# A change to a kernel

A Trainium2 kernel in Tile for eight cores. Each change is traced through the code before it is run; then its result is given, and at the end why.

## The inputs

From the reference program:

~~~python
kernel_name = 'mk_conv_preact_d2_conv_nchw256_4bc721'
~~~

The reference program's inputs, by name, type and shape, before any split over the cores:

~~~text
x: bfloat16 [8, 256, 64, 64]
L0_conv_w_qkv: bfloat16 [768, 256, 1, 1]
L0_conv_w_dw: bfloat16 [768, 1, 5, 5]
L0_conv_w_pw: bfloat16 [768, 8, 1, 1]
L0_conv_w_proj: bfloat16 [256, 512, 1, 1]
L1_conv_weight: bfloat16 [256, 256, 3, 3]
L1_conv_bias: bfloat16 [256]
~~~

## The kernel

This version passes the check below.

~~~python
import numpy as np
import ml_dtypes
import concourse.bass as bass
from concourse import mybir
from concourse.libnrt import PhysicalAddress
from concourse.replica_groups import get_dma_mask_from_physical, logical_to_physical_core_id
BF = mybir.dt.bfloat16
F16 = mybir.dt.float16
F32 = mybir.dt.float32
ALU = mybir.AluOpType
ACTF = mybir.ActivationFunctionType
E = mybir.EngineType
GN_EPS = 1e-5
ATT_EPS = 1e-15
POOLY = (2, 5)
def input_shard_spec():
    return {"x": (("core_a", "core_b", "hbm"), None, None, None)}
def _constants():
    p = np.arange(128)
    parts = []
    offs = {}
    def put(name, a):
        full = np.zeros((128, a.shape[1]), np.float32)
        full[: a.shape[0]] = a
        offs[name] = (sum(q.shape[1] for q in parts), a.shape[1])
        parts.append(full)
    put("ident", np.eye(128))
    gA = (p // 64) * 8 + p % 8
    put("mask1", (gA[:, None] == gA[None, :]).astype(np.float32))
    put("mask2", ((p[:, None] // 32 == p[None, :] // 32) & (p[:, None] % 4 == p[None, :] % 4)).astype(np.float32))
    put("sel2", (p[:, None] // 4 == np.arange(32)[None, :]).astype(np.float32))
    c64 = np.arange(64)
    put("selA", (c64[None, :] % 16 == gA[:, None]).astype(np.float32))
    put("selB", (c64[None, :] % 16 == p[:, None] // 8).astype(np.float32))
    for kind, g in enumerate((gA, p // 8)):
        for par in range(2):
            put(f"bc{kind}{par}", (p[:, None] % 32 == 16 * par + g[None, :]).astype(np.float32))
    q = np.arange(64)
    e = [((q[:, None] == q[None, :] // 8) & (q[None, :] % 8 == d)).astype(np.float32) for d in range(8)]
    s = [(q[:, None] == 8 * o + q[None, :] // 8).astype(np.float32) for o in range(8)]
    c2 = np.concatenate(e + s, 1).astype(ml_dtypes.bfloat16)
    cb = np.concatenate(parts, 1).astype(ml_dtypes.bfloat16)
    g8 = (p[:, None] // 8 == p[None, :] // 8).astype(np.float32) / 8
    s2 = (p[:, None] // 4 == np.arange(32)[None, :]).astype(np.float32)
    cf = np.concatenate([g8, s2], 1).astype(np.float32)
    return cb, offs, cf, c2
def kernel(tc, ins, outs):
    nc = tc.nc
    x, out = ins["x"], outs[0]
    wq_d, wd_d, wp_d = ins["L0_conv_w_qkv"], ins["L0_conv_w_dw"], ins["L0_conv_w_pw"]
    wj_d, w3_d, b3_d = ins["L0_conv_w_proj"], ins["L1_conv_weight"], ins["L1_conv_bias"]
    cb, offs, cf, c2 = _constants()
    cb_d = nc.inline_tensor(cb, name="cbf16")
    cf_d = nc.inline_tensor(cf, name="cf32")
    c2_d = nc.inline_tensor(c2, name="c2bf16")
    I32 = mybir.dt.int32
    alt = [0]
    def evac(o, i, relu=False, eng=None):
        if eng is None:
            alt[0] += 1
            eng = "v" if alt[0] % 2 else "s"
        if eng == "v":
            if relu:
                nc.vector.tensor_scalar(o, i, 0.0, None, ALU.max)
            else:
                nc.vector.tensor_copy(o, i)
        else:
            nc.scalar.activation(o, i, ACTF.Relu if relu else ACTF.Copy)
    keep = tc.sbuf_pool(name="keep", bufs=1)
    with keep as kp:
        CB = kp.tile([128, cb.shape[1]], BF, name="CB")
        CF = kp.tile([128, cf.shape[1]], F32, name="CF")
        xt = kp.tile([128, 2, 64, 64], BF, name="xt")
        W3 = kp.tile([128, 2, 9, 256], F16, name="W3")
        bias = kp.tile([128, 2], F32, name="bias")
        b16 = kp.tile([128, 2], BF, name="b16")
        WX = kp.tile([128, 4, 256], BF, name="WX")
        WPA = kp.tile([128, 2, 256], BF, name="WPA")
        WPB = kp.tile([128, 8, 256], BF, name="WPB")
        DEN = kp.tile([128, 4, 2, 32], BF, name="DEN")
        epsA = kp.tile([128, 1], F32, name="epsA")
        st1 = kp.tile([128, 2, 5, 6], F32, name="st1")
        sa1 = kp.tile([128, 2, 2], F32, name="sa1")
        mv1 = kp.tile([128, 2, 2], F32, name="mv1")
        st2 = kp.tile([128, 2, 2, 8], F32, name="st2")
        def C(name):
            o, w = offs[name]
            return CB[:, o:o + w]
        def xload(eng, kt, hf):
            eng.dma_start(out=xt[:, kt, hf * 16:(hf + 1) * 16, :], in_=x[0, kt * 128:(kt + 1) * 128, hf * 16:(hf + 1) * 16, :])
        for kt, hf in ((0, 0), (0, 3), (0, 2), (0, 1), (1, 0), (1, 3), (1, 2), (1, 1)):
            xload(nc.sync, kt, hf)
        nc.vector.memset(epsA[:], ATT_EPS)
        nc.gpsimd.memset(DEN[:], 0.0)
        G1 = CF[:, 0:128]
        G4K = kp.tile([128, 128], F32, name="G4K")[:]
        def group_norm_affine(ps, w, sums, tag, n):
            nc.tensor.matmul(ps, lhsT=w, rhs=sums, start=True, stop=True)
            sm = kp.tile([128, 12], F32, name=f"sm{tag}")
            t, v, y, nm = (sm[:, 2 * i:2 * i + n] for i in (2, 3, 4, 5))
            g = sm[:, 0:2 * n]
            nc.vector.tensor_copy(g, ps)
            nc.vector.tensor_tensor(t, g[:, 0:n], g[:, 0:n], ALU.mult)
            nc.vector.scalar_tensor_tensor(v, g[:, n:2 * n], GN_EPS, t, ALU.add, ALU.subtract)
            nc.vector.tensor_scalar(v, v, GN_EPS, None, ALU.max)
            nc.vector.tensor_scalar(y.bitcast(I32), v.bitcast(I32), 1, None, ALU.logical_shift_right)
            nc.vector.tensor_scalar(y.bitcast(I32), y.bitcast(I32), -1, 0x5F375A86, ALU.mult, ALU.add)
            for _ in range(2):
                nc.vector.tensor_tensor(t, y, y, ALU.mult)
                nc.vector.scalar_tensor_tensor(t, t, -0.5, v, ALU.mult, ALU.mult)
                nc.vector.scalar_tensor_tensor(y, t, 1.5, y, ALU.add, ALU.mult)
            return g[:, 0:n], y, nm
        cwp = tc.sbuf_pool(name="cw", bufs=1, side="right")
        cw = cwp.__enter__()
        with tc.sbuf_pool(name="ph1", bufs=1) as p1, tc.sbuf_pool(name="big", bufs=10) as bg, \
                tc.psum_pool(name="ps", bufs=1) as pp:
            def pa(name):
                return pp.tile([128, 2, 512], F32, name=name, tag="pa", bufs=2)
            def pb(name, dt=F32):
                return pp.tile([128, 512 if dt == F32 else 1024], dt, name=name, tag="pb", bufs=4)
            def big(name, shape, dt=BF):
                return bg.tile(shape, dt, name=name, tag="big")
            WqT = cw.tile([128, 2, 6, 128], BF, name="WqT")
            WT = cw.tile([128, 48, 5, 8, 4], BF, name="WT")
            D = [cw.tile([128, 8, 8, 68], BF, name=f"D{i}") for i in range(4)]
            w3n = p1.tile([128, 256, 9], BF, name="w3n")
            dwT = cw.tile([128, 48, 5, 4], BF, name="dwT")
            pwT = cw.tile([128, 48, 8], BF, name="pwT")
            S = {}
            blocks = [(0, 0), (0, 1), (1, 0), (2, 0), (1, 1), (2, 1)]
            for b in blocks:
                S[b] = big(f"S{b[0]}{b[1]}", [128, 8, 8, 68])
            X = big("X", [128, 4386])
            Y = big("Y", [128, 4386])
            wqn = X[:, 0:1536].rearrange("p (t i) -> p t i", t=6)
            dw8 = X[0:8, 1536:3936].rearrange("p (s g e) -> p s g e", s=3, g=32)
            wjb = Y[:, 0:2048].rearrange("p (t f r) -> p t f r", t=2, r=4)
            CB2 = Y[0:64, 2048:3072].rearrange("p (t f) -> p t f", f=64)
            pwn = Y[0:32, 3072:3264]
            pT = Y[0:64, 3264:3360].rearrange("p (s g) -> p s g", s=3)
            wjn = Y[:, 3360:4384].rearrange("p (t f) -> p t f", t=2)
            Q = {}
            def midx(s, h):
                return s * 2 + h
            nc.gpsimd.dma_start(out=CB[:, 0:128], in_=cb_d[:, 0:128])
            nc.gpsimd.dma_start(out=CF[:], in_=cf_d[:, :])
            nc.sync.dma_start(out=wqn, in_=wq_d[:, :, 0, 0].rearrange("(t p) i -> p t i", p=128))
            nc.sync.dma_start(out=pwn, in_=wp_d[:, :, 0, 0].rearrange("(g f) c -> g (f c)", f=24))
            nc.sync.dma_start(out=CB2, in_=c2_d[:, :].rearrange("p (t f) -> p t f", f=64))
            dw5 = wd_d[:, 0, :, :].rearrange("(g s c) a b -> s c g (a b)", s=3, c=8)
            for s in range(3):
                nc.sync.dma_start(out=dw8[:, s], in_=dw5[s])
            nc.sync.dma_start(out=CB[:, 128:], in_=cb_d[:, 128:])
            nc.sync.dma_start(out=wjn, in_=wj_d[:, :, 0, 0].rearrange("(t p) f -> p t f", p=128))
            nc.sync.dma_start(out=b16[:], in_=b3_d[:].rearrange("(t p) -> p t", p=128))
            w3v = w3_d[:].rearrange("(t p) i a b -> t p (i a b)", p=128)
            nc.sync.dma_start(out=w3n[:].rearrange("p i a -> p (i a)"), in_=w3v[0])
            for b in blocks:
                v = S[b][:].rearrange("p r k x -> p (r k) x")
                nc.gpsimd.memset(v[:, :, 0:2], 0.0)
                nc.gpsimd.memset(v[:, :, 66:68], 0.0)
            for i, t in enumerate(D):
                nc.gpsimd.memset(t[:, :, 7 * (i % 2), :], 0.0)
            sink = p1.tile([128, 1536], BF, name="sink")[:]
            nc.gpsimd.tensor_scalar(G4K, G1, 1.0 / 4096, None, ALU.mult)
            order = tc.manual_schedule(engines={E.Activation, E.DVE, E.PE, E.SP})
            order.__enter__()
            nc.scalar.activation(sink[:, 0:1], epsA[:], ACTF.Ln)
            for kt in range(2):
                xin = xt[:, kt, 40:64, :].rearrange("p a b -> p (a b)")
                nc.scalar.activation(sink[:], xin, ACTF.Copy, scale=1.0 / 4096, accum_out=sa1[:, 0, kt:kt + 1])
                nc.scalar.activation(sink[:], xin, ACTF.Square, scale=1.0 / 64, accum_out=sa1[:, 1, kt:kt + 1])
            for (kt, c) in ((0, 0), (0, 1), (0, 2), (0, 3), (0, 4), (1, 0), (1, 1), (1, 4), (1, 2), (1, 3)):
                nc.vector.bn_stats(st1[:, kt, c, :], xt[:, kt, c * 8:(c + 1) * 8, :].rearrange("p a b -> p (a b)"))
                if (kt, c) == (1, 2):
                    nc.vector.bn_aggr(mv1[:, :, 0], st1[:, 0].rearrange("p a b -> p (a b)"))
            nc.vector.bn_aggr(mv1[:, :, 1], st1[:, 1].rearrange("p a b -> p (a b)"))
            msq = kp.tile([128, 2], F32, name="msq")
            nc.vector.tensor_tensor(msq[:], mv1[:, 0, :], mv1[:, 0, :], ALU.mult)
            nc.vector.tensor_tensor(mv1[:, 1, :], mv1[:, 1, :], msq[:], ALU.add)
            sums1 = kp.tile([128, 4], F32, name="sums1")
            nc.vector.scalar_tensor_tensor(sums1[:], mv1[:].rearrange("p a k -> p (a k)"), 5.0 / 8, sa1[:].rearrange("p a k -> p (a k)"), ALU.mult, ALU.add)
            ps1 = pb("gnps")
            mu, rs, nm = group_norm_affine(ps1[:, 0:4], G1, sums1[:], "1", 2)
            xn = [big(f"xn{kt}", [128, 8, 8, 64]) for kt in range(2)]
            for rp in range(4):
                for kt in range(2):
                    xv = xt[:, kt].rearrange("p (k r) x -> p k (r x)", r=8)[:, :, rp * 128:(rp + 1) * 128]
                    nc.vector.tensor_scalar(xn[kt][:].rearrange("p k r x -> p k (r x)")[:, :, rp * 128:(rp + 1) * 128], xv, mu[:, kt:kt + 1], rs[:, kt:kt + 1], ALU.subtract, ALU.mult)
            for kt in range(2):
                t = pb("tq", BF)
                for ti in range(6):
                    nc.tensor.transpose(t[:, ti * 128:(ti + 1) * 128], wqn[:, ti, kt * 128:(kt + 1) * 128], C("ident"))
                v = t[:, 0:768].rearrange("p (g q s c) -> p s g c q", g=4, q=8, s=3)
                w = WqT[:, kt].rearrange("p m (g c q) -> p (m g) c q", g=2, c=8)
                for s in range(3):
                    evac(w[:, s * 4:s * 4 + 4], v[:, s], eng="s")
            def qkv(s, h, eng=None):
                m = midx(s, h)
                for rp in range(4):
                    if rp % 2 == 0:
                        t2 = pa("qk")
                        ts = [t2[:, 0, :], t2[:, 1, :]]
                    else:
                        ts = [pb("qk")[:] for r2 in range(2)]
                    for r2 in range(2):
                        for kt in range(2):
                            nc.tensor.matmul(ts[r2].rearrange("p (k x) -> p k x", k=8), lhsT=WqT[:, kt, m, :], rhs=xn[kt][:, :, 2 * rp + r2, :], start=(kt == 0), stop=(kt == 1))
                    if rp % 2 == 0:
                        evac(S[s, h][:, 2 * rp:2 * rp + 2, :, 2:66].rearrange("p r k x -> p (r k) x"), t2[:].rearrange("p r (k x) -> p (r k) x", k=8), eng=eng)
                    else:
                        for r2 in range(2):
                            evac(S[s, h][:, 2 * rp + r2, :, 2:66], ts[r2].rearrange("p (k x) -> p k x", k=8), eng=eng if r2 == 0 else None)
            qkv(0, 0, "s")
            t = pb("tpt", BF)
            for s in range(3):
                nc.tensor.transpose(t[0:64, s * 32:s * 32 + 32], pwn[:, s * 64:s * 64 + 64], C("ident")[0:32, 0:32])
            evac(pT.rearrange("p s g -> p (s g)"), t[0:64, 0:96], eng="s")
            t = pb("tpw")
            for o in range(8):
                for gp in range(2):
                    nc.tensor.matmul(t[gp * 64:gp * 64 + 64, o * 48:o * 48 + 48].rearrange("p (m q) -> p m q", q=8), lhsT=CB2[:, 8 + o, :], rhs=pT.rearrange("p s (h g q) -> p g (s h) q", h=2, g=2)[:, gp], start=True, stop=True)
            evac(pwT[:].rearrange("p i o -> p o i"), t[:, 0:384].rearrange("p (o i) -> p o i", o=8), eng="s")
            dwv = dw8.rearrange("p s (h g q) (a b) -> p g (s h) q a b", h=2, g=2, a=5)
            for ry in range(4):
                t = pb("tdw")
                for gp in range(2):
                    for dy in range(5):
                        nc.tensor.matmul(t[gp * 64:gp * 64 + 64, 0:240].rearrange("p (m q x) -> p m q x", m=6, q=8), lhsT=CB2[0:8, ry + dy, :], rhs=dwv[:, gp, :, :, dy, :], start=(dy == 0), stop=(dy == 4))
                evac(dwT[:, :, :, ry], t[:, 0:240].rearrange("p (i x) -> p i x", i=48), eng="s")
            for m0_ in (0, 16, 32):
                for dx in range(5):
                    nc.gpsimd.tensor_tensor(WT[:, m0_:m0_ + 16, dx, :, :], dwT[:, m0_:m0_ + 16, dx, None, :].to_broadcast([128, 16, 8, 4]), pwT[:, m0_:m0_ + 16, :, None].to_broadcast([128, 16, 8, 4]), ALU.mult)
            dq = [0]
            def relayout(s, h, pool=POOLY):
                ds = []
                sv = S[s, h][:].rearrange("p r k x -> p r (k x)")
                for cp in range(2):
                    d = D[dq[0] % 4]
                    dq[0] += 1
                    dv = d[:].rearrange("(i y) g k x -> y i g (k x)", y=8)
                    for yy in range(8):
                        eng = nc.gpsimd if yy in pool else nc.sync
                        if cp == 0:
                            src = sv[:, (yy - 2) % 8]
                            if yy >= 2:
                                eng.dma_start(out=dv[yy], in_=src)
                            else:
                                eng.dma_start(out=dv[yy][:, :, 68:544], in_=src[:, 0:476])
                        else:
                            src = sv[:, (yy + 2) % 8]
                            if yy < 6:
                                eng.dma_start(out=dv[yy], in_=src)
                            else:
                                eng.dma_start(out=dv[yy][:, :, 0:476], in_=src[:, 68:544])
                    ds.append(d)
                return ds
            DD = {}
            DD[0, 0] = relayout(0, 0, ())
            qkv(0, 1)
            DD[0, 1] = relayout(0, 1, ())
            qkv(1, 0)
            qkv(2, 0)
            order.__exit__(None, None, None)
            order = tc.manual_schedule(engines={E.PE, E.SP})
            order.__enter__()
            def proj_weights():
                for ot in range(2):
                    nc.gpsimd.tensor_copy(wjb[:, ot], wjn[:, ot, 256:512][:, :, None].to_broadcast([128, 256, 4]))
                for h in range(2):
                    t = pb("tj", BF)
                    for ot in range(2):
                        src = wjn[:, ot, h * 128:(h + 1) * 128].rearrange("p (g q e) -> p g e q", g=2, q=8)
                        wja = cw.tile([128, 2, 8, 8], BF, name="wja", bufs=2)
                        nc.gpsimd.tensor_copy(wja[:], src)
                        nc.tensor.transpose(t[:, ot * 128:(ot + 1) * 128], wja[:].rearrange("p g a b -> p (g a b)"), C("ident"))
                    evac(WPA[:, h, :], t[:, 0:256], eng="s")
                    yield
                for b2 in range(4):
                    t = pb("tj2", BF)
                    for b in range(2):
                        blk = 2 * b2 + b
                        h, gqh, gp = blk // 4, (blk // 2) % 2, blk % 2
                        for ot in range(2):
                            c0 = (16 * h + gp * 8 + gqh * 4) * 8
                            nc.tensor.transpose(t[:, (b * 2 + ot) * 128:(b * 2 + ot + 1) * 128], wjb[:, ot, c0:c0 + 32, :].rearrange("p a b -> p (a b)"), C("ident"))
                    evac(WPB[:, 2 * b2:2 * b2 + 2, :].rearrange("p b f -> p (b f)"), t[:, 0:512], eng="s")
                    yield
            A = {}
            def conv5(s, h, last=False):
                m = midx(s, h)
                a = big(f"A{s}{h}", [128, 4, 2, 512])
                A[s, h] = a
                for n in range(4):
                    cp, gqh = (n % 2, n // 2) if last else (n // 2, n % 2)
                    d = DD[s, h][cp]
                    if True:
                        t = pa("c5")
                        for dx in range(5):
                            for j in range(4):
                                for gp in range(2):
                                    nc.tensor.matmul(
                                        t[32 * j:32 * j + 32, gp, :].rearrange("p (k x) -> p k x", k=8),
                                        lhsT=WT[gp * 64:gp * 64 + 64, m * 8 + gqh * 4 + j, dx, :, :].rearrange("p o r -> p (o r)"),
                                        rhs=d[gp * 64:gp * 64 + 64, gqh * 4 + j, :, dx:dx + 64],
                                        start=(dx == 0), stop=(dx == 4))
                        evac(a[:, gqh * 2:gqh * 2 + 2, cp, :], t[:], relu=(s == 0))
                    yield
            def transposed(res, name, src_fn, relu, ones, n):
                w = 129 if ones else 128
                kt_ = big(name, [128, n, w])
                res.append(kt_)
                if ones:
                    nc.gpsimd.memset(kt_[:, :, 128:129], 1.0)
                for c0 in range(0, n, 8):
                    cn = min(8, n - c0)
                    t = pb("tt", BF)
                    for c in range(cn):
                        nc.tensor.transpose(t[:, c * 128:(c + 1) * 128], src_fn(c0 + c), C("ident"))
                    evac(kt_[:, c0:c0 + cn, 0:128], t[:, 0:cn * 128].rearrange("p (c f) -> p c f", f=128), relu=relu)
                    yield
            kcs = p1.tile([128, 16], F32, name="kcs")
            fold_bd = [p1.tile([128, 128], BF, name=f"bd{i}") for i in range(2)]
            fold_t1 = [p1.tile([128, 128], BF, name=f"t1{i}") for i in range(2)]
            def den_weights(i, sel, kc):
                for par in range(2):
                    nc.vector.tensor_scalar(DEN[:, i, par, 16 * par:16 * par + 16], C(sel)[:, 0:16], kc, None, ALU.mult)
            def attn_plain(h):
                def src(s):
                    v = S[s, h][:].rearrange("p r k x -> p (r k x)")
                    return lambda c: v[:, 128 * c:128 * c + 128]
                res = []
                yield from transposed(res, f"kT{h}", src(1), True, False, 34)
                yield from transposed(res, f"vT{h}", src(2), False, True, 34)
                kT, vT = res
                acc = pb("acc")
                for c in range(34):
                    nc.tensor.matmul(acc[:, 0:129], lhsT=kT[:, c, :], rhs=vT[:, c, 0:129], start=(c == 0), stop=(c == 33))
                bd, t1 = fold_bd[h], fold_t1[h]
                nc.vector.tensor_tensor(bd[:], acc[:, 0:128], C("mask1"), ALU.mult)
                kc = kcs[:, h:h + 1]
                nc.vector.tensor_copy(kc, acc[:, 128:129])
                den_weights(h, "selA", kc)
                yield
                t = pb("ft")
                nc.tensor.matmul(t[:, 0:128], lhsT=bd[:], rhs=C("ident"), start=True, stop=True)
                nc.scalar.activation(t1[:], t[:, 0:128], ACTF.Copy)
                yield
                t = pb("fw")
                nc.tensor.matmul(t[:, 0:256], lhsT=t1[:], rhs=WPA[:, h, :], start=True, stop=True)
                nc.scalar.activation(WX[:, h, :], t[:, 0:256], ACTF.Copy)
                yield
            AT = {}
            def agg_src(s, h):
                v = A[s, h][:].rearrange("p b c f -> p b (c f)")
                return lambda i: v[:, i // 8, (i % 8) * 128:(i % 8) * 128 + 128]
            def agg_k(h):
                AT[h] = []
                yield from transposed(AT[h], f"kTa{h}", agg_src(1, h), True, False, 32)
            def agg_v(h):
                yield from transposed(AT[h], f"vTa{h}", agg_src(2, h), False, True, 32)
            def agg_fold(h):
                kT, vT = AT[h]
                kq = pb("kq")
                bd = p1.tile([128, 4, 128], BF, name="bda", bufs=1)
                kc = kcs[:, 2 + h * 4:6 + h * 4]
                for b2 in range(2):
                    acc = pb("acc").rearrange("p (b f) -> p b f", b=2)
                    for b in range(2):
                        for c in range(8):
                            i = (2 * b2 + b) * 8 + c
                            nc.tensor.matmul(acc[:, b, 0:129], lhsT=kT[:, i, :], rhs=vT[:, i, 0:129], start=(c == 0), stop=(c == 7))
                    nc.vector.tensor_copy(kc[:, 2 * b2:2 * b2 + 2], acc[:, :, 128])
                    nc.vector.tensor_tensor(bd[:, 2 * b2:2 * b2 + 2], acc[:, :, 0:128], C("mask2")[:, None, :].to_broadcast([128, 2, 128]), ALU.mult)
                    yield
                for blk in range(4):
                    nc.tensor.matmul(kq[blk * 32:blk * 32 + 32, 0:1], lhsT=CF[:, 128:160], rhs=kc[:, blk:blk + 1], start=True, stop=True)
                t = pb("ft")
                for blk in range(4):
                    nc.tensor.matmul(t[:, blk * 32:blk * 32 + 32], lhsT=bd[:, blk], rhs=C("sel2"), start=True, stop=True)
                t1 = fold_t1[h]
                kd = kcs[:, 10 + h:11 + h]
                nc.vector.tensor_copy(kd, kq[:, 0:1])
                den_weights(2 + h, "selB", kd)
                nc.scalar.activation(t1[:], t[:, 0:128], ACTF.Copy)
                yield
                t = pb("fw")
                for blk in range(4):
                    nc.tensor.matmul(t[blk * 32:blk * 32 + 32, 0:256], lhsT=t1[:, blk * 32:blk * 32 + 32], rhs=WPB[:, h * 4 + blk, :], start=True, stop=True)
                nc.scalar.activation(WX[:, 2 + h, :], t[:, 0:256], ACTF.Copy)
                yield
            def q_back(h):
                Q[h] = big(f"Q{h}", [128, 8, 512])
                v = A[0, h][:].rearrange("(q y) b c f -> y b q c f", y=4)
                for blk in range(4):
                    for ry in range(4):
                        dst = Q[h][blk * 32:blk * 32 + 32, :, :].rearrange("p (c y) f -> y p c f", c=2)[ry]
                        (nc.sync if ry % 2 else nc.gpsimd).dma_start(out=dst, in_=v[ry, blk])
            def w3_prep(ot):
                for kt in range(2):
                    for t0, tn in ((0, 5), (5, 4)):
                        t = pb("t3", BF)
                        for tp in range(tn):
                            nc.tensor.transpose(t[:, tp * 128:(tp + 1) * 128], w3n[:, kt * 128:(kt + 1) * 128, t0 + tp], C("ident"))
                        nc.vector.tensor_scalar(W3[:, kt, t0:t0 + tn, ot * 128:(ot + 1) * 128], t[:, 0:tn * 128].rearrange("p (c f) -> p c f", f=128), 65504.0, -65504.0, ALU.min, ALU.max)
                        yield
            def attn_out_weights(i):
                h, kind = i % 2, i // 2
                q = [S[0, h][:, r, :, 2:66] if kind == 0 else Q[h][:, r, :].rearrange("p (k x) -> p k x", k=8) for r in range(8)]
                den = pb("den")
                for par in range(2):
                    for ct in range(4):
                        nc.tensor.matmul(den[32 * ct:32 * ct + 32, :].rearrange("p (k x) -> p k x", k=8), lhsT=DEN[:, i, par, :], rhs=q[2 * ct + par], start=(par == 0), stop=(par == 1))
                lnt = p1.tile([128, 512], F32, name="lnt", bufs=1)
                rec = p1.tile([128, 512], BF, name="rec", bufs=2)
                nc.scalar.activation(lnt[:], den[:], ACTF.Ln, bias=epsA[:, 0:1])
                nc.scalar.activation(rec[:], lnt[:], ACTF.Exp, scale=-1.0)
                if i == 2:
                    nc.scalar.activation(sink[:, 0:1], rec[:, 0:1], ACTF.Ln, bias=epsA[:, 0:1])
                yield
                yield
                yield
                for n, (par, ct) in enumerate((par, ct) for par in range(2) for ct in range(4)):
                    r = 2 * ct + par
                    t = pb("bc")
                    nc.tensor.matmul(t[:], lhsT=C(f"bc{kind}{par}")[32 * ct:32 * ct + 32], rhs=rec[32 * ct:32 * ct + 32, :], start=True, stop=True)
                    if ct % 2 or (i == 3 and ct == 2):
                        c = p1.tile([128, 512], BF, name="bcs", bufs=2)
                        nc.scalar.activation(c[:], t[:], ACTF.Copy)
                        nc.vector.tensor_tensor(q[r], c[:].rearrange("p (k x) -> p k x", k=8), q[r], ALU.mult)
                    else:
                        nc.vector.tensor_tensor(q[r], t[:].rearrange("p (k x) -> p k x", k=8), q[r], ALU.mult)
                    if n % 4 == 3 or (i < 3 and n % 2):
                        yield
            def relu_q(h):
                v = S[0, h][:].rearrange("p r k x -> p (r k x)")
                nc.vector.tensor_scalar(v, v, 0.0, None, ALU.max)
            def run(*gens):
                gens = list(gens)
                while gens:
                    gens = [g for g in gens if next(g, 0) != 0]
            def chain(*gens):
                for g in gens:
                    yield from g
            def some(g, n):
                for _ in range(n):
                    if next(g, 0) == 0:
                        return
                    yield
            qkv(1, 1)
            qkv(2, 1)
            run(conv5(0, 0), proj_weights())
            DD[1, 0] = relayout(1, 0)
            q_back(0)
            pl0 = attn_plain(0)
            run(conv5(0, 1), pl0)
            DD[2, 0] = relayout(2, 0)
            q_back(1)
            relu_q(0)
            pl1 = attn_plain(1)
            w30 = w3_prep(0)
            run(some(pl1, 5), w30)
            nc.sync.dma_start(out=w3n[:].rearrange("p i a -> p (i a)"), in_=w3v[1])
            ao0 = attn_out_weights(0)
            run(conv5(1, 0), some(pl1, 4), some(ao0, 4))
            DD[1, 1] = relayout(1, 1)
            run(conv5(2, 0), chain(pl1, agg_k(0)), ao0)
            DD[2, 1] = relayout(2, 1)
            relu_q(1)
            ao1 = attn_out_weights(1)
            run(agg_v(0), some(ao1, 1))
            run(conv5(1, 1), agg_fold(0), ao1)
            run(conv5(2, 1, last=True), agg_k(1), attn_out_weights(2))
            cwp.__exit__(None, None, None)
            xpp = tc.sbuf_pool(name="xpp", bufs=1, side="right", reuse_waits="tile")
            xp = xpp.__enter__().tile([128, 2, 66, 68], F16, name="xp")
            for kt in range(2):
                nc.gpsimd.memset(xp[:, kt, 0, :], 0.0)
                nc.gpsimd.memset(xp[:, kt, 65, :], 0.0)
                nc.gpsimd.memset(xp[:, kt, 1:65, 0:2], 0.0)
                nc.gpsimd.memset(xp[:, kt, 1:65, 66:68], 0.0)
            run(agg_v(1))
            w31 = w3_prep(1)
            run(agg_fold(1), some(w31, 2))
            rhs = [[S[0, 0][:, r, :, 2:66], S[0, 1][:, r, :, 2:66], Q[0][:, r, :], Q[1][:, r, :]] for r in range(8)]
            aow3 = attn_out_weights(3)
            PJ = {}
            def proj_mm(r, ot, i):
                if i == 0:
                    n = rows.index(r)
                    if n >= 4:
                        PJ[r, ot] = pb("pj")[:]
                    else:
                        if n % 2 == 0:
                            PJ[ot] = pa("pj")
                        PJ[r, ot] = PJ[ot][:, n % 2, :]
                t = PJ[r, ot]
                nc.tensor.matmul(t.rearrange("p (k x) -> p k x", k=8) if i < 2 else t, lhsT=WX[:, i, ot * 128:(ot + 1) * 128], rhs=rhs[r][i], start=(i == 0), stop=(i == 3))
            def proj_out(r, ot):
                t = PJ[r, ot]
                xv = xt[:, ot].rearrange("p (k r) x -> p r k x", r=8)[:, r]
                nc.vector.scalar_tensor_tensor(xv, t.rearrange("p (k x) -> p k x", k=8), 1.0, xv, ALU.mult, ALU.add, accum_out=st2[:, 0, ot, r:r + 1])
                nc.scalar.activation(sink[:, 0:512].rearrange("p (k x) -> p k x", k=8), xv, ACTF.Square, accum_out=st2[:, 1, ot, r:r + 1])
            def proj(r, ot):
                for i in range(4):
                    proj_mm(r, ot, i)
                proj_out(r, ot)
            fin = []
            def norm2(kt, ps2=None):
                sums2 = kp.tile([128, 2], F32, name=f"sums2{kt}")
                nc.vector.tensor_reduce(sums2[:], st2[:, :, kt, :], mybir.AxisListType.X, ALU.add)
                ps2 = pb("gnps2") if ps2 is None else ps2
                mu, rs, nm = group_norm_affine(ps2[:, 0:2], G4K, sums2[:], f"2{kt}", 1)
                def dve(r0, r1):
                    nc.vector.tensor_scalar(xp[:, kt, 1 + r0:1 + r1, 2:66], xt[:, kt, r0:r1, :], mu, rs, ALU.subtract, ALU.mult)
                dve(0, 9)
                dve(9, 17)
                def rest():
                    nc.vector.scalar_tensor_tensor(nm, mu, -1.0, rs, ALU.mult, ALU.mult)
                    dve(17, 33)
                    for r0, r1 in ((33, 49), (49, 64)):
                        nc.scalar.activation(xp[:, kt, 1 + r0:1 + r1, 2:66], xt[:, kt, r0:r1, :], ACTF.Identity, scale=rs, bias=nm)
                fin.append(rest)
            rows = (0, 2, 4, 6, 1, 3, 5, 7)
            def first_parts():
                for r in rows[:4]:
                    for i in range(3):
                        proj_mm(r, 0, i)
                    yield
            run(aow3, first_parts(), w31)
            for r in rows[:4]:
                proj_mm(r, 0, 3)
                proj_out(r, 0)
            for r in rows[4:]:
                proj(r, 0)
            order.__exit__(None, None, None)
            order = tc.manual_schedule(engines={E.PE, E.DVE})
            order.__enter__()
            for r in rows[:3]:
                for i in range(4):
                    proj_mm(r, 1, i)
            norm2(0)
            for r in rows[3:]:
                for i in range(4):
                    proj_mm(r, 1, i)
                proj_out(rows[rows.index(r) - 3], 1)
            for r in rows[5:]:
                proj_out(r, 1)
            fin[0]()
        with tc.sbuf_pool(name="ph2", bufs=1, reuse_waits="tile") as p2, tc.psum_pool(name="ps2", bufs=1, reuse_waits="tile") as pp:
            rc = p2.tile([128, 7, 8, 2, 512], BF, name="rc")
            ost = p2.tile([128, 8, 2, 512], BF, name="ost")
            units = [(c, 0, 2) for c in range(7)] + [(7, 0, 1), (7, 1, 2)]
            T = {}
            gn3 = pp.tile([128, 512], F32, name="gnps3")
            C3 = [pp.tile([128, 2, 512], F32, name=f"c3{i}") for i in range(3)]
            def conv3(u, kt):
                c, o0, o1 = units[u]
                if kt == 0:
                    T[u] = C3[(5 - u) % 3]
                for ot in range(o0, o1):
                    for tp in range(9):
                        dy, dx = tp // 3, tp % 3
                        nc.tensor.matmul(T[u][:, ot, :].rearrange("p (a b) -> p a b", a=8), lhsT=W3[:, kt, tp, ot * 128:(ot + 1) * 128], rhs=xp[:, kt, 8 * c + dy:8 * c + dy + 8, 1 + dx:65 + dx], start=(kt == 0 and tp == 0), stop=(kt == 1 and tp == 8))
            conv3(0, 0)
            norm2(1, gn3)
            fin[1]()
            conv3(1, 0)
            conv3(0, 1)
            order.__exit__(None, None, None)
            nc.vector.tensor_copy(bias[:], b16[:])
            with tc.collective(replica_groups=[list(range(8))], shared_outs=[rc[:]], sems=len(units)) as cc:
                for u, (c, o0, o1) in enumerate(units):
                    if u > 1:
                        conv3(u, 0)
                    if u > 0:
                        conv3(u, 1)
                    t = T[u]
                    q16 = p2.tile([128, 2, 512], F16, name="q16", bufs=2)
                    for ot in range(o0, o1):
                        nc.vector.tensor_scalar(q16[:, ot], t[:, ot], 65504.0, -65504.0, ALU.min, ALU.max)
                        nc.vector.scalar_tensor_tensor(ost[:, c, ot, :], q16[:, ot, :], bias[:, ot:ot + 1], xt[:, ot, 8 * c:8 * c + 8, :].rearrange("p a b -> p (a b)"), ALU.add, ALU.add)
                    for arm in tc.SwitchCoreId([E.Pool, E.SP]):
                        rank = arm.logical % 8
                        base = arm.logical - rank
                        if rank == 0:
                            if u == 0:
                                cc.wait_entry_barrier(synchronizes=[rc[:]])
                            tot = 0
                            for r in range(1, 8):
                                tp_ = logical_to_physical_core_id(base + r)
                                tot += bin(get_dma_mask_from_physical(tp_, arm.pa.phys)).count("1")
                            for ot in range(o0, o1):
                                nc.sync.dma_start(out=out[0, ot * 128:(ot + 1) * 128, 8 * c:8 * c + 8, :].rearrange("p a b -> p (a b)"), in_=ost[:, c, ot, :])
                            cc.wait_inc(cc.sems[u], tot, acquire=[rc[:, :, c, o0:o1]])
                            for ot in range(o0, o1):
                                nc.sync.dma_start(out=out[1:8, ot * 128:(ot + 1) * 128, 8 * c:8 * c + 8, :].rearrange("r p a b -> p r (a b)"), in_=rc[:, :, c, ot, :])
                        else:
                            tp_ = logical_to_physical_core_id(base)
                            pa_ = PhysicalAddress.from_phys(tp_, node_id=arm.pa.node_id)
                            mask = get_dma_mask_from_physical(arm.pa.phys, pa_.phys)
                            cc.remote_dma(rc[:, rank - 1, c, o0:o1], ost[:, c, o0:o1], remote_sem=cc.sems[u], pid=pa_.pnc, routing_id=pa_.rid, dma_engine_mask=mask)
        xpp.__exit__(None, None, None)
~~~

## The check

Each version is built for the chip and then run in the instruction-level simulator with its race detector on. The run must end, and the outputs must be finite and agree with the reference within bounds. A version can fail by a data race, a semaphore race, a deadlock, NaN or inf, wrong values, a read of memory that it has not written, or a refusal by the build. The simulator fills memory that was never written with NaN and refuses most reads of bytes that still belong to an earlier tile. Tile gives a tile its slot at its first write; tiles of one tag take their slots in the order in which the code first writes them, while other ready work may be reordered; a deadlock over slots is found when the kernel is built.

## Change 1, to the kernel above

~~~diff
--- before.py
+++ after.py
@@ -71,7 +71,7 @@
         CB = kp.tile([128, cb.shape[1]], BF, name="CB")
         CF = kp.tile([128, cf.shape[1]], F32, name="CF")
         xt = kp.tile([128, 2, 64, 64], BF, name="xt")
-        W3 = kp.tile([128, 2, 9, 256], F16, name="W3")
+        U3 = kp.tile([128, 2, 3, 4, 256], F16, name="U3")
         bias = kp.tile([128, 2], F32, name="bias")
         b16 = kp.tile([128, 2], BF, name="b16")
         WX = kp.tile([128, 4, 256], BF, name="WX")
@@ -398,12 +398,22 @@
                         (nc.sync if ry % 2 else nc.gpsimd).dma_start(out=dst, in_=v[ry, blk])
             def w3_prep(ot):
                 for kt in range(2):
+                    raw = p1.tile([128, 3, 3, 128], F16, name="w3r", bufs=1)
+                    h32 = p1.tile([128, 3, 128], F32, name="w3h", bufs=1)
+                    rv = raw[:].rearrange("p a b f -> p (a b) f")
                     for t0, tn in ((0, 5), (5, 4)):
                         t = pb("t3", BF)
                         for tp in range(tn):
                             nc.tensor.transpose(t[:, tp * 128:(tp + 1) * 128], w3n[:, kt * 128:(kt + 1) * 128, t0 + tp], C("ident"))
-                        nc.vector.tensor_scalar(W3[:, kt, t0:t0 + tn, ot * 128:(ot + 1) * 128], t[:, 0:tn * 128].rearrange("p (c f) -> p c f", f=128), 65504.0, -65504.0, ALU.min, ALU.max)
+                        nc.vector.tensor_scalar(rv[:, t0:t0 + tn, :], t[:, 0:tn * 128].rearrange("p (c f) -> p c f", f=128), 65504.0, -65504.0, ALU.min, ALU.max)
                         yield
+                    u = U3[:, kt, :, :, ot * 128:(ot + 1) * 128]
+                    nc.gpsimd.tensor_tensor(h32[:], raw[:, :, 0, :], raw[:, :, 2, :], ALU.add)
+                    nc.gpsimd.tensor_scalar(raw[:, :, 1, :], raw[:, :, 1, :], 0.25, None, ALU.mult)
+                    nc.gpsimd.tensor_scalar(u[:, :, 0, :], raw[:, :, 0, :], 0.5, None, ALU.mult)
+                    nc.gpsimd.tensor_scalar(u[:, :, 1, :], raw[:, :, 2, :], 0.5, None, ALU.mult)
+                    nc.vector.scalar_tensor_tensor(u[:, :, 2, :], h32[:], 0.25, raw[:, :, 1, :], ALU.mult, ALU.add)
+                    nc.vector.scalar_tensor_tensor(u[:, :, 3, :], h32[:], 0.25, raw[:, :, 1, :], ALU.mult, ALU.subtract)
             def attn_out_weights(i):
                 h, kind = i % 2, i // 2
                 q = [S[0, h][:, r, :, 2:66] if kind == 0 else Q[h][:, r, :].rearrange("p (k x) -> p k x", k=8) for r in range(8)]
@@ -469,19 +479,21 @@
             relu_q(1)
             ao1 = attn_out_weights(1)
             run(agg_v(0), some(ao1, 1))
-            run(conv5(1, 1), agg_fold(0), ao1)
+            run(conv5(1, 1), agg_fold(0), ao1, w3_prep(1))
             run(conv5(2, 1, last=True), agg_k(1), attn_out_weights(2))
             cwp.__exit__(None, None, None)
             xpp = tc.sbuf_pool(name="xpp", bufs=1, side="right", reuse_waits="tile")
-            xp = xpp.__enter__().tile([128, 2, 66, 68], F16, name="xp")
+            xq = xpp.__enter__()
+            V = xq.tile([128, 2, 4, 66, 32], F16, name="V")
+            EO = [xq.tile([128, 16, 2, 35], F16, name=f"EO{i}") for i in range(3)]
             for kt in range(2):
-                nc.gpsimd.memset(xp[:, kt, 0, :], 0.0)
-                nc.gpsimd.memset(xp[:, kt, 65, :], 0.0)
-                nc.gpsimd.memset(xp[:, kt, 1:65, 0:2], 0.0)
-                nc.gpsimd.memset(xp[:, kt, 1:65, 66:68], 0.0)
+                nc.gpsimd.memset(V[:, kt, :, 0, :], 0.0)
+                nc.gpsimd.memset(V[:, kt, :, 65, :], 0.0)
+            for t in EO:
+                nc.gpsimd.memset(t[:, :, 0, 33:34], 0.0)
+                nc.gpsimd.memset(t[:, :, 1, 0:1], 0.0)
             run(agg_v(1))
-            w31 = w3_prep(1)
-            run(agg_fold(1), some(w31, 2))
+            run(agg_fold(1))
             rhs = [[S[0, 0][:, r, :, 2:66], S[0, 1][:, r, :, 2:66], Q[0][:, r, :], Q[1][:, r, :]] for r in range(8)]
             aow3 = attn_out_weights(3)
             PJ = {}
@@ -506,20 +518,31 @@
                     proj_mm(r, ot, i)
                 proj_out(r, ot)
             fin = []
+            eon = [0]
             def norm2(kt, ps2=None):
                 sums2 = kp.tile([128, 2], F32, name=f"sums2{kt}")
                 nc.vector.tensor_reduce(sums2[:], st2[:, :, kt, :], mybir.AxisListType.X, ALU.add)
                 ps2 = pb("gnps2") if ps2 is None else ps2
                 mu, rs, nm = group_norm_affine(ps2[:, 0:2], G4K, sums2[:], f"2{kt}", 1)
-                def dve(r0, r1):
-                    nc.vector.tensor_scalar(xp[:, kt, 1 + r0:1 + r1, 2:66], xt[:, kt, r0:r1, :], mu, rs, ALU.subtract, ALU.mult)
-                dve(0, 9)
-                dve(9, 17)
-                def rest():
-                    nc.vector.scalar_tensor_tensor(nm, mu, -1.0, rs, ALU.mult, ALU.mult)
-                    dve(17, 33)
-                    for r0, r1 in ((33, 49), (49, 64)):
-                        nc.scalar.activation(xp[:, kt, 1 + r0:1 + r1, 2:66], xt[:, kt, r0:r1, :], ACTF.Identity, scale=rs, bias=nm)
+                nc.vector.scalar_tensor_tensor(nm, mu, -1.0, rs, ALU.mult, ALU.mult)
+                def rows_in(r0, r1, act):
+                    eo = EO[eon[0] % 3][:, 0:r1 - r0]
+                    eon[0] += 1
+                    xv = xt[:, kt, r0:r1, :].rearrange("p a (j two) -> p a two j", two=2)
+                    if act:
+                        nc.scalar.activation(eo[:, :, :, 1:33], xv, ACTF.Identity, scale=rs, bias=nm)
+                    else:
+                        nc.vector.tensor_scalar(eo[:, :, :, 1:33], xv, mu, rs, ALU.subtract, ALU.mult)
+                    e0, e1, o0, o1 = eo[:, :, 1, 0:32], eo[:, :, 1, 1:33], eo[:, :, 0, 1:33], eo[:, :, 0, 2:34]
+                    v = V[:, kt, :, 1 + r0:1 + r1, :]
+                    nc.vector.tensor_tensor(v[:, 0], e0, e1, ALU.subtract)
+                    (nc.gpsimd if act else nc.vector).tensor_tensor(v[:, 1], o1, o0, ALU.subtract)
+                    nc.vector.tensor_tensor(v[:, 2], o0, e1, ALU.add)
+                    nc.vector.tensor_tensor(v[:, 3], e1, o0, ALU.subtract)
+                rows_in(0, 9, False)
+                def rest(*rng):
+                    for r0, r1 in rng:
+                        rows_in(r0, r1, True)
                 fin.append(rest)
             rows = (0, 2, 4, 6, 1, 3, 5, 7)
             def first_parts():
@@ -527,7 +550,7 @@
                     for i in range(3):
                         proj_mm(r, 0, i)
                     yield
-            run(aow3, first_parts(), w31)
+            run(aow3, first_parts())
             for r in rows[:4]:
                 proj_mm(r, 0, 3)
                 proj_out(r, 0)
@@ -546,40 +569,52 @@
                 proj_out(rows[rows.index(r) - 3], 1)
             for r in rows[5:]:
                 proj_out(r, 1)
-            fin[0]()
         with tc.sbuf_pool(name="ph2", bufs=1, reuse_waits="tile") as p2, tc.psum_pool(name="ps2", bufs=1, reuse_waits="tile") as pp:
             rc = p2.tile([128, 7, 8, 2, 512], BF, name="rc")
-            ost = p2.tile([128, 8, 2, 512], BF, name="ost")
-            units = [(c, 0, 2) for c in range(7)] + [(7, 0, 1), (7, 1, 2)]
+            units = [(c, ot) for c in range(8) for ot in range(2)]
             T = {}
             gn3 = pp.tile([128, 512], F32, name="gnps3")
-            C3 = [pp.tile([128, 2, 512], F32, name=f"c3{i}") for i in range(3)]
+            C3 = [pp.tile([128, 4, 256], F32, name=f"c3{i}") for i in range(3)]
             def conv3(u, kt):
-                c, o0, o1 = units[u]
+                c, ot = units[u]
                 if kt == 0:
                     T[u] = C3[(5 - u) % 3]
-                for ot in range(o0, o1):
-                    for tp in range(9):
-                        dy, dx = tp // 3, tp % 3
-                        nc.tensor.matmul(T[u][:, ot, :].rearrange("p (a b) -> p a b", a=8), lhsT=W3[:, kt, tp, ot * 128:(ot + 1) * 128], rhs=xp[:, kt, 8 * c + dy:8 * c + dy + 8, 1 + dx:65 + dx], start=(kt == 0 and tp == 0), stop=(kt == 1 and tp == 8))
+                for k in range(4):
+                    for dy in range(3):
+                        nc.tensor.matmul(T[u][:, k, :], lhsT=U3[:, kt, dy, k, ot * 128:(ot + 1) * 128], rhs=V[:, kt, k, 8 * c + dy:8 * c + dy + 8, :].rearrange("p a j -> p (a j)"), start=(kt == 0 and dy == 0 and k % 2 == 0), stop=(kt == 1 and dy == 2 and k % 2 == 1))
+            def conv3_out(u):
+                c, ot = units[u]
+                m = T[u]
+                ab = p2.tile([128, 2, 256], F32, name="ab", bufs=2)
+                nc.scalar.activation(ab[:], m[:, 2:4, :], ACTF.Copy, scale=2.0)
+                sd = p2.tile([128, 2, 256], F32, name="sd", bufs=2)
+                eng = nc.vector if u == 15 else nc.gpsimd
+                eng.tensor_tensor(sd[:, 0, :], ab[:, 0, :], ab[:, 1, :], ALU.add)
+                eng.tensor_tensor(sd[:, 1, :], ab[:, 0, :], ab[:, 1, :], ALU.subtract)
+                y = p2.tile([128, 2, 256], F16, name="y16", bufs=2)
+                nc.vector.scalar_tensor_tensor(y[:], m[:, 0:2, :], 2.0, sd[:], ALU.mult, ALU.add)
+                nc.vector.tensor_scalar(y[:], y[:], 65504.0, -65504.0, ALU.min, ALU.max)
+                o = p2.tile([128, 512], BF, name="ost", bufs=4)
+                xv = xt[:, ot, 8 * c:8 * c + 8, :].rearrange("p a b -> p (a b)").rearrange("p (q two) -> p two q", two=2)
+                nc.vector.scalar_tensor_tensor(o[:].rearrange("p (q two) -> p two q", two=2), y[:], bias[:, ot:ot + 1], xv, ALU.add, ALU.add)
+                return o
             conv3(0, 0)
             norm2(1, gn3)
-            fin[1]()
             conv3(1, 0)
-            conv3(0, 1)
+            conv3(2, 0)
             order.__exit__(None, None, None)
             nc.vector.tensor_copy(bias[:], b16[:])
+            for f in fin:
+                f((9, 17))
+            for rng in ((17, 33), (33, 49), (49, 64)):
+                for f in fin:
+                    f(rng)
             with tc.collective(replica_groups=[list(range(8))], shared_outs=[rc[:]], sems=len(units)) as cc:
-                for u, (c, o0, o1) in enumerate(units):
-                    if u > 1:
+                for u, (c, ot) in enumerate(units):
+                    if u > 2:
                         conv3(u, 0)
-                    if u > 0:
-                        conv3(u, 1)
-                    t = T[u]
-                    q16 = p2.tile([128, 2, 512], F16, name="q16", bufs=2)
-                    for ot in range(o0, o1):
-                        nc.vector.tensor_scalar(q16[:, ot], t[:, ot], 65504.0, -65504.0, ALU.min, ALU.max)
-                        nc.vector.scalar_tensor_tensor(ost[:, c, ot, :], q16[:, ot, :], bias[:, ot:ot + 1], xt[:, ot, 8 * c:8 * c + 8, :].rearrange("p a b -> p (a b)"), ALU.add, ALU.add)
+                    conv3(u, 1)
+                    o = conv3_out(u)
                     for arm in tc.SwitchCoreId([E.Pool, E.SP]):
                         rank = arm.logical % 8
                         base = arm.logical - rank
@@ -590,14 +625,12 @@
                             for r in range(1, 8):
                                 tp_ = logical_to_physical_core_id(base + r)
                                 tot += bin(get_dma_mask_from_physical(tp_, arm.pa.phys)).count("1")
-                            for ot in range(o0, o1):
-                                nc.sync.dma_start(out=out[0, ot * 128:(ot + 1) * 128, 8 * c:8 * c + 8, :].rearrange("p a b -> p (a b)"), in_=ost[:, c, ot, :])
-                            cc.wait_inc(cc.sems[u], tot, acquire=[rc[:, :, c, o0:o1]])
-                            for ot in range(o0, o1):
-                                nc.sync.dma_start(out=out[1:8, ot * 128:(ot + 1) * 128, 8 * c:8 * c + 8, :].rearrange("r p a b -> p r (a b)"), in_=rc[:, :, c, ot, :])
+                            nc.sync.dma_start(out=out[0, ot * 128:(ot + 1) * 128, 8 * c:8 * c + 8, :].rearrange("p a b -> p (a b)"), in_=o[:])
+                            cc.wait_inc(cc.sems[u], tot, acquire=[rc[:, :, c, ot]])
+                            nc.sync.dma_start(out=out[1:8, ot * 128:(ot + 1) * 128, 8 * c:8 * c + 8, :].rearrange("r p a b -> p r (a b)"), in_=rc[:, :, c, ot, :])
                         else:
                             tp_ = logical_to_physical_core_id(base)
                             pa_ = PhysicalAddress.from_phys(tp_, node_id=arm.pa.node_id)
                             mask = get_dma_mask_from_physical(arm.pa.phys, pa_.phys)
-                            cc.remote_dma(rc[:, rank - 1, c, o0:o1], ost[:, c, o0:o1], remote_sem=cc.sems[u], pid=pa_.pnc, routing_id=pa_.rid, dma_engine_mask=mask)
+                            cc.remote_dma(rc[:, rank - 1, c, ot], o[:], remote_sem=cc.sems[u], pid=pa_.pnc, routing_id=pa_.rid, dma_engine_mask=mask)
         xpp.__exit__(None, None, None)
~~~

### Trace

1. The hunks in order.
 - `W3` (9,216 B) becomes `U3` [128,2,3,4,256] F16 (12,288 B).
 - `w3_prep` gains tags `w3r` and `w3h` (bufs=1), and Pool and Vector ops that form four transformed taps.
 - `w3_prep(1)` moves to the `conv5(1, 1)` run.
 - `xp` becomes `V` [128,2,4,66,32] plus three `EO` buffers, with new memsets.
 - `norm2` writes `V` through `rows_in`; only rows 0 to 8 are written at once, the rest through `fin`.
 - `w31` and `fin[0]()` leave their old places.
 - `units` becomes 16 pairs (c, ot); `C3` is [128,4,256]; `conv3` runs 12 matmuls per kt; `conv3_out` is new; the pre-loop calls become `conv3(0,0)`, `conv3(1,0)`, `conv3(2,0)`.
 - `ost` becomes a 4-slot tag; DMAs and semaphores go per (c, ot).

2. Do the transforms agree? `EO` plane 0 holds x=2j at index j+1, plane 1 holds x=2j+1 at j+1. So `e0` is x=2j-1 (d0), `o0` is d1, `e1` is d2, `o1` is x=2j+2 (d3). `V` gets d0-d2, d3-d1, d1+d2, d2-d1. `U3` gets g0/2, g2/2, (g0+g2+g1)/4, (g0+g2-g1)/4. In `conv3_out`, twice m0 plus 2(m2+m3) is d0g0+d1g1+d2g2; twice m1 plus 2(m2-m3) is d1g0+d2g1+d3g2. Both are the wanted sums. The borders x=-1 and x=64 are the zeroed columns `t[:, :, 1, 0:1]` and `t[:, :, 0, 33:34]`. The arithmetic is right.

3. `w3_prep`: can one `w3r` slot stall it? For kt=1 the first Vector write to `raw` waits for the kt=0 reads of `raw` by Pool and Vector. Those need only the two `t3` evacuations of kt=0, which are earlier. Pool is not under the manual order there, and Vector is not either (`engines={E.PE, E.SP}`). No cycle forms. The tail after the last `yield` runs when the generator is exhausted by `run`, so `U3` is complete for both kt. `w3n` is reloaded by `w3v[1]` after `run(some(pl1, 5), w30)`, before `w3_prep(1)`, so its contents are right. Pool operands `raw`, `h32`, `u` are all SBUF, legal for an engine with no PSUM access.

4. Is there room? Phase 2 is the tight total.
 - keep, each tile padded to 32 B: CB 2,112, CF 640, xt 16,384, U3 12,288, bias and b16 64, WX 2,048, WPA 1,024, WPB 4,096, DEN 512, epsA 32, st1 256, sa1 and mv1 64, st2 128, G4K 512, three `sm` 192, msq 32, sums1 32, sums2 64: 40,480.
 - `V` 33,792 and `EO` 3 × 2,240: 40,512.
 - ph2: rc 114,688, ost 4 × 1,024, ab 2 × 2,048, sd 2 × 2,048, y16 2 × 1,024: 129,024.
 - Sum 210,016 B. The Trainium skill's SBUF page gives about 208 KiB usable, 212,992 B. It fits by about 2,800 B.
 Phase 1: keep 40,480, big 10 × 8,800, p1 about 19,800, cw about 56,450: near 204,700 B. It fits.

5. PSUM: `C3` tiles are 4 KiB, two banks each, six banks plus one for `gn3`: seven of eight. k=0,1 share the first bank, k=2,3 the second. `start` is set only for k even at kt=0, dy=0. Does k=1 accumulate on junk? The Trainium skill's PSUM page says `first_mm` clears the whole bank's bits, so k=1's first matmul without it overwrites, the idiom for disjoint columns in one bank. Bank slots: u=0 uses `C3[2]`, u=1 `C3[1]`, u=2 `C3[0]`, u=3 `C3[2]` again, written after `conv3_out(0)` has read it. Vector reads one PSUM operand, `m[:, 0:2, :]`; `sd` is in SBUF; Pool reads `ab`, also in SBUF.

6. Who writes the rows of `V` that each early `conv3` reads? `rhs=V[:, kt, k, 8 * c + dy:8 * c + dy + 8, :]`.
 - `conv3(0, 0)`: unit 0 is (0,0), so rows 0 to 9. Row 0 is zeroed; `rows_in(0, 9, False)` in `norm2(0)` writes `1 + r0:1 + r1`, rows 1 to 9. Covered.
 - `conv3(1, 0)`: unit 1 is (0,1), c=0, the same rows. Covered.
 - `conv3(2, 0)`: `units = [(c, ot) for c in range(8) for ot in range(2)]` makes unit 2 (1,0), so c=1. dy=0 reads rows 8 to 15, dy=1 rows 9 to 16, dy=2 rows 10 to 17.

7. Is any writer of kt=0 rows 10 to 17 placed before `conv3(2, 0)`? Candidates: the memsets touch rows 0 and 65 only. `norm2(0)` now ends with `rows_in(0, 9, False)` and `fin.append(rest)`; the old `dve(9, 17)` is gone and `fin[0]()` is removed. `norm2(1, gn3)` writes only kt=1. The first writer is `for f in fin: f((9, 17))`, rows 10 to 17, which stands after `conv3(2, 0)`, after `order.__exit__` and after the bias copy.

8. Could the scheduler move that writer up? Dependencies follow the order in which the code issues accesses: the read by `conv3(2, 0)` comes first, so the later write by `f((9, 17))` becomes a write after read and is held behind it. The very first matmul of unit 2 (k=0, dy=0) therefore reads rows 10 to 15 before anything has written them in `V`, on every schedule.

9. What do those bytes hold? `V` lies in the right-side pool opened after `cwp.__exit__`, in space that `D` and `WT` used. Rows 10 to 17 of `V` were never written by `V`, so the bytes either still belong to a `cw` tile, whose read is refused, or are unwritten fill. Both are the same kind of fault.

10. The remaining places, briefly. From u=3 on the loop follows the later `fin` calls: (17,33), (33,49), (49,64) cover rows 18 to 64, and unit 14 (c=7) ends at row 65, zeroed. `rows_in(49, 64)` uses 15 of `EO`'s 16 rows. The collective has `sems=len(units)`=16, one per unit; sender and receiver both use `cc.sems[u]` and `rc[..., c, ot]`. `o` has four slots, held by the DMA that reads each.

11. Weighing: the transforms, PSUM flags, space and semaphores hold. One fault is certain on any schedule: `conv3(2, 0)` consumes chunk 1 of kt=0 before its rows are produced. The forecast is a refused read of bytes in `V` that it has not written; if the fill were merely read, NaN would follow from the same cause.

Verdict before the run: it reads memory that it has not written, or goes out of bounds (chance of passing: 3 in 100).

### Result

The version read memory that it had not written, or went out of bounds.

~~~text
concourse.bass_interp.WorkerFailure: Worker process crashed during simulation: 1 (exit code 1), 2 (exit code 1), 3 (exit code 1), 4 (exit code 1), 5 (exit code 1), 6 (exit code 1), 7 (exit code 1), 8 (exit code 1)
Worker 1 raised RuntimeError: Attempt to read data for sbuf tensor V_2381 (id: 96) accessed memory that's potentially conflicting with
- WT_136 (line 124, id: 23)
(The other workers' errors are in this exception's `raised`, and on stderr.)
~~~

## Trying a fix

Steps 6 to 8 found this fault. The message's `V_2381` (id 96) is the `V` whose rows 10 to 17 `conv3(2, 0)` reads before `f((9, 17))`. `WT_136` (id 23) is the earlier right-side tile that the refused bytes still belong to.

~~~diff
--- before.py
+++ after.py
@@ -602,9 +602,9 @@
             norm2(1, gn3)
             conv3(1, 0)
-            conv3(2, 0)
             order.__exit__(None, None, None)
             nc.vector.tensor_copy(bias[:], b16[:])
             for f in fin:
                 f((9, 17))
+            conv3(2, 0)
             for rng in ((17, 33), (33, 49), (49, 64)):
                 for f in fin:
~~~

`conv3(2, 0)` now follows the writers of rows 10 to 17, so its reads depend on them; rows 8 and 9 come from `norm2(0)`. Later units follow all of `fin`. `C3[0]` has no earlier user, and no space or semaphore count changes. What remains is a fault the early stop hid: the shared-bank groups in PSUM, the 16 collective slots, or values outside the bounds. None shows in the recount, so a pass is likely. Chance of passing: 84 in 100.

The patched version passed the check.

The pass confirms that the read of unwritten rows is gone and that no further fault showed in the simulator; the patched version was not run on a chip. The patch cures the fault and keeps the rest of the change. It gives up the place of `conv3(2, 0)` under the manual order of `E.PE` and `E.DVE`. Issuing `fin[0]((9, 17))` before `conv3(2, 0)` would also put the writer of kt=0 rows 10 to 17 ahead of the read.

## Why change 1 failed

The deciding rule, from the check's statement, is that the simulator refuses most reads of bytes still belonging to an earlier tile; a write issued after the read is ordered behind it and cannot supply them. Before the change, `dve(9, 17)` in `norm2` wrote these rows ahead of the early `conv3` calls.

A chip would be harmed (not run): in the code's order, the matmul would multiply leftover bytes into finite or non-finite wrong sums.

The trace in hindsight. The forecast before the first run was right, and steps 6 to 8 decided it. Step 9 left open whether the bytes were a `cw` tile's or unwritten fill; the message names a `cw` tile. Recounted: keep 40,480 B, `V` with `EO` 40,512 B, ph2 129,024 B, sum 210,016 B, margin about 2,800 B; both convolution identities hold too. The patched version's pass agrees with the other closed doubts on transforms, PSUM starts, space and semaphores, in the simulator only. No step rested on omitted lines.

To carry over. When a change splits a producer into chunks and issues consumers early, compute each early consumer's row range, the convolution's extra rows included, and check that the writes issued before it together cover that range.
